# A change to a kernel

A Trainium2 kernel in raw Bass. Each change is traced through the code before it is run; then its result is given, and at the end why.

## The inputs

From the reference program:

~~~python
kernel_name = 'mk_gps_d2_gnn_r8_24d7ae'
~~~

The reference program's inputs, by name, type and shape:

~~~text
x: float32 [1250, 768]
src: int32 [40000]
dst: int32 [40000]
edge_weight: float32 [40000]
L0_gnn_W1: float32 [768, 768]
L0_gnn_a_src1: float32 [8, 96]
L0_gnn_a_dst1: float32 [8, 96]
L0_gnn_b1: float32 [768]
L0_gnn_W2: float32 [768, 768]
L0_gnn_a_src2: float32 [1, 768]
L0_gnn_a_dst2: float32 [1, 768]
L0_gnn_b2: float32 [768]
L0_mix_W_qkv: float32 [2304, 768]
L0_mix_W_proj: float32 [768, 768]
L0_mix_b_proj: float32 [768]
L0_ffn_Wg: float32 [768, 8]
L0_ffn_W1: float32 [8, 768, 384]
L0_ffn_b1: float32 [8, 384]
L0_ffn_W2: float32 [8, 384, 768]
L0_ffn_b2: float32 [8, 768]
L1_gnn_Wd: float32 [768, 24]
L1_gnn_bd: float32 [24]
L1_gnn_Wu: float32 [24, 768]
L1_gnn_bu: float32 [768]
L1_gnn_W1: float32 [768, 256]
L1_gnn_b1: float32 [256]
L1_gnn_W2: float32 [256, 768]
L1_gnn_b2: float32 [768]
L1_mix_w_qkv: float32 [768, 2304]
L1_mix_w_proj: float32 [768, 768]
L1_mix_ln_in_g: float32 [768]
L1_mix_ln_in_b: float32 [768]
L1_mix_ln_out_g: float32 [768]
L1_mix_ln_out_b: float32 [768]
L1_ffn_w1: float32 [256, 768, 16]
L1_ffn_w2: float32 [768, 256, 16]
~~~

## The kernel

This version passes the check below. Parts that the changes do not touch are left out, as marked.

~~~python
from contextlib import ExitStack
import concourse.bass as bass
from concourse import mybir
ALU = mybir.AluOpType
ACT = mybir.ActivationFunctionType
AXX = mybir.AxisListType.X
F32 = mybir.dt.float32
I32 = mybir.dt.int32
BF16 = mybir.dt.bfloat16
FP16 = mybir.dt.float16
STAGE = 99
NODES, D, EDGES = 1250, 768, 40000
P = 128
TILE = 125
NT = NODES // TILE
KT = D // P
HALF = D // 2
HEADS, HC = 8, D // 8
FH, FD = 12, 64
EXP, DF = 8, 384
# ... lines 21 to 43 left out
ERING = 3
NTAU = (2 * NODES + EXP * (TAU - 1)) // TAU
FULL = -(-NODES // TAU)
# ... lines 47 to 52 stand in the diff
    return (m - 58) // 2 if m % 2 == 0 and 58 <= m < 58 + 2 * NT else None
def make_plan():
    packets, pieces, last, place = {}, {}, {}, []
    ring, turn, fill = [[0, 1, 2, 3]], [0], [0] * 4
    def packet(*key, slot=None):
# ... lines 58 to 60 left out
        packets[key] = len(packets)
# ... lines 62 to 66 left out
    def used(*keys):
        for k in keys:
            last[k] = len(packets) - 1
# ... lines 70 to 72 left out
    def token_major(name, w0, w1):
        a, b = piece(*w0), piece(*w1)
        for i in range(NT):
            packet(name, i)
        used(a, b)
# ... lines 78 to 89 left out
    token_major("mk", ("mWk", 0), ("mWk", 1))
    ring[0] = [0, 1, 2]
    token_major("mv", ("mWv", 0), ("mWv", 1))
# ... lines 93 to 103 left out
    for m in range(HEADS * NT):
# ... lines 105 to 121 left out
    used(a, b)
    packet("al2", slot=3)
    a, b = piece("gW2", 0), piece("gW2", 1)
# ... lines 125 to 131 stand in the diff
        if j >= 1:
            packet("T", "xf", j - 1, slot=2)
        if j >= 2:
# ... lines 135 to 144 left out
    for q in range(2):
        packet("cwT", q)
# ... lines 147 to 174 left out
    token_major("vk", ("vWk", 0), ("vWk", 1))
# ... lines 176 to 204 left out
    return packets, pieces, last, place
def build(nc: bass.Bass, A, out):
    packets, pieces, last, packet_at = make_plan()
    with ExitStack() as ctx:
# ... lines 209 to 211 left out
        arena = ctx.enter_context(nc.sbuf_tensor("arena", [P, R_ACC + R_XT + R_CT + R_AA + R_H + R_WS], F32))
# ... lines 213 to 223 left out
        xT = xt_r[:, 0:KT * NODES].rearrange("p (k n) -> p k n", k=KT)
        H = h_r[0:TILE, 0:NT * D].rearrange("p (t d) -> p t d", t=NT)
# ... lines 226 to 293 left out
        qT = acc_r[:, 0:KT * NODES].rearrange("p (k n) -> p k n", k=KT)
        yT = xT
        tK = [ct_r[0:TILE, 6400:6400 + D], ws_r[0:TILE, 6912:6912 + D]]
# ... lines 297 to 302 left out
        yN = [ws_r[0:TILE, 2304 + D * b:2304 + D * b + D] for b in range(2)]
        H97 = h_r[0:TILE, 0:NT * HEADS * (HC + 1)].rearrange("p (t h c) -> p t h c", t=NT, h=HEADS)
        H769 = h_r[0:TILE, 0:NT * (D + 1)].rearrange("p (t c) -> p t c", t=NT)
        negA = aa_r[0:TILE, 0:6250].bitcast(BF16).rearrange("p (t n) -> p t n", t=NT)
        srow = [aa_r[:, 6250 + NODES * b:7500 + NODES * b] for b in range(2)]
# ... lines 308 to 310 left out
        AT = [aa_r[0:TILE, NODES * b:NODES * b + NODES] for b in range(AHEAD)]
        drow = [[aa_r[:, 5000 + 2500 * b + NODES * w:6250 + 2500 * b + NODES * w] for w in range(2)] for b in range(2)]
        e2 = [aa_r[0:TILE, 10000 + NODES * b:11250 + NODES * b] for b in range(2)]
        x2T = aa_r[:, 0:KT * NODES].rearrange("p (k n) -> p k n", k=KT)
        tX = [aa_r[0:TILE, 7500 + D * b:7500 + D * b + D] for b in range(2)]
        x2 = [aa_r[0:TILE, 9036 + D * b:9036 + D * b + D] for b in range(3)]
# ... lines 317 to 319 left out
        AT2 = [xt_r[0:TILE, NODES * i:NODES * i + NODES] for i in range(6)] + \
            [aa_r[0:TILE, 7500 + NODES * i:8750 + NODES * i] for i in range(4)]
        drow2 = [ws_r[:, 0:NODES], aa_r[:, 11250:12500]]
        e2b = [ct_r[0:TILE, 6400:6400 + NODES], AT2[8]]
        alS_d = nc.dram_tensor("al_src", (HEADS, NODES), F32).ap()
        gD_d = nc.dram_tensor("al_dst", (2, HEADS, NODES), F32).ap()
        alS2_d = nc.dram_tensor("al2_src", (1, NODES), F32).ap()
        gD2_d = nc.dram_tensor("al2_dst", (2, 1, NODES), F32).ap()
        ro = [0]
        def rcut(n):
            ro[0] += n
            assert ro[0] <= R_WS
            return ws_r[:, ro[0] - n:ro[0]]
        wg = rcut(KT * EXP).rearrange("p (k e) -> p k e", k=KT)
        pr, rank, cw, chosen, pref, posf, ptmp = (rcut(NT * EXP)[0:TILE].rearrange("p (t e) -> p t e", t=NT)
                                                  for _ in range(7))
        seen = rcut((NT + 1) * EXP)[0:TILE].rearrange("p (t e) -> p t e", t=NT + 1)
        above, tie = (rcut(EXP * EXP)[0:TILE].rearrange("p (e f) -> p e f", e=EXP) for _ in range(2))
# ... lines 338 to 343 stand in the diff
        ysloti = rcut(2 * NT)[0:TILE].bitcast(I32).rearrange("p (k t) -> p k t", k=2)
        share = rcut(2 * NT)[0:TILE].rearrange("p (k t) -> p k t", k=2)
        before = ws_r[:, 6912:7040]
# ... lines 347 to 351 left out
        full = rcut(EXP * FULL).rearrange("p (e n) -> p e n", e=EXP)
        ntau = rcut(EXP)
        sums = rcut(EXP * EXP).rearrange("p (e f) -> p e f", e=EXP)
        ends = rcut(EXP)
        begin = rcut(EXP)
        past = ws_r[:, 7214:7214 + NTAU * (EXP + 1)].rearrange("p (t e) -> p t e", t=NTAU)
        isexp = rcut(NTAU * EXP).rearrange("p (t e) -> p t e", t=NTAU)
        btmp = rcut(NTAU * EXP).rearrange("p (t e) -> p t e", t=NTAU)
        b1t = rcut(NTAU * 3).rearrange("p (t f) -> p t f", t=NTAU)
        eidf = rcut(NTAU)
# ... lines 362 to 369 stand in the diff
        w1s = [r[:, 0:2304].rearrange("p (k n) -> p k n", k=KT) for r in (aa_r[:, 0:4608], aa_r[:, 4608:9216], h_r)]
        w2s = [r[:, 2304:4608].rearrange("p (k n) -> p k n", k=3) for r in (aa_r[:, 0:4608], aa_r[:, 4608:9216], h_r)]
        xs2 = [aa_r[:, 9216 + D * n:9984 + D * n] for n in range(ERING)]
        xsT = [ct_r[:, D * n:D * n + D].rearrange("p (k n) -> p k n", k=KT) for n in range(2)]
        hTt = [ct_r[:, 1536 + HALF * n:1920 + HALF * n].rearrange("p (f n) -> p f n", f=3) for n in range(2)]
        yb = [ct_r[:, 4608 + D * n:4608 + D * n + D] for n in range(3)]
        back = [[H[:, t, :] for t in range(NT)],
                [aa_r[0:TILE, D * t:D * t + D] for t in range(NT)]]
        xs_d = nc.dram_tensor("xs_rows", (EXP * ROOM, D), F32).ap()
        y_d = nc.dram_tensor("y_rows", (NTAU * TAU, D), F32).ap()
        nmean = rcut(NT)[0:TILE]
# ... lines 381 to 383 left out
        wu = ws_r[0:RANK, 6380:6380 + D]
        wuT = ws_r[:, 7150:7150 + KT * (RANK + 1)].rearrange("p (k r) -> p k r", k=KT)
        WF = ws_r[0:RANK + 1, 7300:7300 + HID]
        uT = ct_r[0:RANK + 1, 5100:5100 + NODES]
        G1 = ct_r[0:TILE, 0:NT * HID].rearrange("p (t c) -> p t c", t=NT)
        G2 = ct_r[0:TILE, 5120:5120 + NT * HID].rearrange("p (t c) -> p t c", t=NT)
        agT = ct_r[:, 2560:2560 + 2 * NODES].rearrange("p (k n) -> p k n", k=2)
        vK = aa_r[0:TILE, 0:NT * D].rearrange("p (t d) -> p t d", t=NT)
        atT = aa_r[:, 5300:5300 + KT * NODES].rearrange("p (k n) -> p k n", k=KT)
        vWv = [h_r[:, 2304 * b:2304 * b + 2304] for b in range(2)]
        vWp0 = ct_r[:, 5376:7680]
        sq = ct_r[0:TILE, 0:D]
        kvrow = ct_r[0:TILE, D:2 * D]
        kvsum = ct_r[0:TILE, 2 * D:3 * D]
# ... lines 398 to 411 left out
        def halves(r):
            return [r[:, 4 * D * c:4 * D * c + 4 * D].rearrange("p (r o) -> p r o", r=4) for c in range(2)]
        def chunks(r, n):
            return [r[:, D * q:D * q + D] for q in range(n)]
# ... lines 416 to 418 left out
        packet_ready = sem("packet_ready")
        slot_free = [sem(f"slot_free{n}") for n in range(4)]
        piece_in = [sem(f"piece_in{n}") for n in range(3)]
        act_step = sem("act_step")
        dve_step = sem("dve_step")
        pool_step = sem("pool_step")
        events = {}
        def ev(name):
            if name not in events:
                events[name] = sem("ev_" + name)
            return events[name]
        def slot(g):
            return ps[:, packet_at[g][0], :]
# ... lines 432 to 442 left out
            def step(self, ins):
                ins.then_inc(self.semaphore, 1)
                self.n += 1
                return ins
            def settle(self):
                self.engine.wait_ge(self.semaphore, self.n)
        def take(engine, *key):
            g = packets[key]
            engine.wait_ge(packet_ready, g + 1)
# ... lines 452 to 454 left out
        def gone(engine, *key):
            g = packets[key]
# ... lines 457 to 460 left out
        def emptied(engine, *key):
            s, n = packet_at[packets[key]]
# ... lines 463 to 465 left out
        def _(sp):
            def load(dst, src, name):
                sp.dma_start(dst, src, allow_slow_non_contiguous=(name == "cols")).then_inc(ev(name), 16)
            sp.wait_ge(ev("raw_filled"), 1)
            for a, t in enumerate((A["src"], A["dst"], A["edge_weight"])):
                t = t.bitcast(F32) if a < 2 else t
                full = t[0:2 * P * P].rearrange("(r p e) -> p r e", r=2, p=P)
                load(raw[:, a, 0:2, :], full, "edges")
                load(raw[0:56, a, 2, :], t[2 * P * P:312 * P].rearrange("(p e) -> p e", p=56), "edges")
                load(raw[56:57, a, 2, 0:64], t[312 * P:EDGES].rearrange("(p e) -> p e", p=1), "edges")
            rows_x = A["x"].rearrange("(t p) d -> p t d", p=TILE)
            load(acc[0:120], rows_x[0:120], "x")
            load(acc[120:TILE], rows_x[120:TILE], "x")
            load(eb1, A["L0_ffn_b1"].rearrange("e (f p) -> p e f", p=P), "cols")
            load(bu_c, A["L1_gnn_bu"].rearrange("(k p) -> p k", p=P), "cols")
            load(bd_c[0:RANK], A["L1_gnn_bd"].rearrange("(k p) -> p k", p=RANK), "cols")
            for w, n in enumerate(("in_g", "in_b", "out_g", "out_b")):
                load(gb_c[:, w, :], A["L1_mix_ln_" + n].rearrange("(k p) -> p k", p=P), "cols")
            load(rowb[0:TILE], A["L0_gnn_b1"].partition_broadcast(TILE), "rowb")
            for w, n in enumerate(("src", "dst")):
                load(arow[w], A[f"L0_gnn_a_{n}1"].rearrange("h c -> (h c)").partition_broadcast(TILE), "arow")
            def square(t, lo):
                return t[:, lo:lo + HALF].rearrange("(k p) n -> p k n", p=P)
            WT = {"mWk": (A["mixT"], D), "mWv": (A["mixT"], 2 * D), "mWq": (A["mixT"], 0), "mWp": (A["projT"], 0),
                  "gW1": (A["L0_gnn_W1"], 0), "gW2": (A["L0_gnn_W2"], 0),
                  "vWq": (A["L1_mix_w_qkv"], 0), "vWk": (A["L1_mix_w_qkv"], D), "vWv": (A["L1_mix_w_qkv"], 2 * D),
                  "vWp": (A["L1_mix_w_proj"], 0)}
            order = sorted(pieces, key=pieces.get)
# ... lines 494 to 500 stand in the diff
                    dst, src = wslot[n % 3].rearrange("p (k n) -> p k n", k=KT), square(t, lo + HALF * key[1])
                elif name == "cW2":
                    dst = wslot[n % 3][:, 0:2 * D].rearrange("p (k n) -> p k n", k=2)
# ... lines 504 to 506 left out
            load(xs_d.rearrange("(p q) (c n) -> p (q c) n", p=P, c=3),
                 zero16.bitcast(F32).unsqueeze(1).broadcast_to([P, 3 * EXP * ROOM // P, 256]), "xs_zero")
            for key in order[0:3]:
# ... lines 510 to 514 left out
            load(w2f, A["L0_gnn_W2"].rearrange("(k p) n -> p k n", p=P), "w2f")
            sp.wait_ge(ev("deg_sum"), 1)
            for w, n in enumerate(("src", "dst")):
                load(a2row[:, w, :], A[f"L0_gnn_a_{n}2"].rearrange("h c -> (h c)").partition_broadcast(P), "w2f")
            for key in order[3:5]:
# ... lines 520 to 523 left out
            for key in order[5:10]:
                send(key)
            sp.wait_ge(packet_ready, packets["yv", NT - 1] + 1)
            load(acc[0:120], rows_x[0:120], "x_back")
            load(acc[120:TILE], rows_x[120:TILE], "x_back")
            sp.wait_ge(packet_ready, packets["T", "y", NT - 1] + 1)
            send(order[10])
            sp.wait_ge(ev("rowb_used"), 1)
            load(rowb[0:TILE], A["L0_mix_b_proj"].partition_broadcast(TILE), "rowb")
            send(order[11])
            sp.wait_ge(ev("spill_neg"), 32)
            load(negX[0:120], A["spill_n"][0:120], "neg_back")
            load(negX[120:TILE], A["spill_n"][120:TILE], "neg_back")
            sp.wait_ge(ev("rowb_used"), 2)
            load(rowb[0:TILE], A["L0_gnn_b2"].partition_broadcast(TILE), "rowb")
# ... lines 539 to 545 stand in the diff
                if t >= ERING:
                    sp.wait_ge(packet_ready, packets["sh", t - ERING, 2] + 1)
                sp.dma_start(w1s[t % ERING], A["L0_ffn_W1"][bass.ds(e, 1)].rearrange("e (k p) n -> p (e k) n", p=P))\
                    .then_inc(ev(f"w1_{t % ERING}"), 16)
                if t >= ERING:
                    sp.wait_ge(packet_ready, packets["so", t - ERING] + 1)
                sp.dma_start(w2s[t % ERING], A["L0_ffn_W2"][bass.ds(e, 1)].rearrange("e (k p) n -> p (e k) n", p=P))\
                    .then_inc(ev(f"w2_{t % ERING}"), 16)
            def dispatched(t):
                if t >= ERING:
                    sp.wait_ge(packet_ready, packets["sT", t - ERING] + 1)
# ... lines 557 to 567 left out
            load(wd, A["L1_gnn_Wd"].rearrange("(k p) r -> p k r", p=P), "wd")
            load(wu, A["L1_gnn_Wu"], "wd")
            load(w1c, A["L1_gnn_W1"].rearrange("(k p) n -> p k n", p=P), "wd")
            sp.wait_ge(ev("rowb_used"), 3)
            load(rowb[0:TILE, 0:HID], A["L1_gnn_b1"].partition_broadcast(TILE), "rowb")
            sp.wait_ge(ev("ln_x3"), NT)
            load(WA[0:120], A["spill_w"][0:120], "wa_back")
            load(WA[120:TILE], A["spill_w"][120:TILE], "wa_back")
            send(("cW2",))
            send(("vWk", 0))
            sp.wait_ge(packet_ready, packets["cg", NT - 1] + 1)
            send(("vWk", 1))
            sp.wait_ge(ev("rowb_used"), 4)
            load(rowb[0:TILE], A["L1_gnn_b2"].partition_broadcast(TILE), "rowb")
            sp.wait_ge(packet_ready, packets["T", "hin", NT - 1] + 1)
            for b in range(2):
                load(vWv[b].rearrange("p (k n) -> p k n", k=KT), square(A["L1_mix_w_qkv"], 2 * D + HALF * b), "vWv")
            sp.wait_ge(packet_ready, packets["cb", 1, 1] + 1)
            load(vWp0.rearrange("p (k n) -> p k n", k=KT), square(A["L1_mix_w_proj"], 0), "vWp0")
            for key in order:
                if key[0] in ("vWq", "vWp"):
                    send(key)
            def second(m):
                for c in range(2):
                    load(w2b[m][c], A["kw2"][4 * m:4 * m + 4, c * P:c * P + P].rearrange("r p o -> p r o"), f"kw2_{m}")
            for key in order:
                if key[0] == "kW1":
                    n = pieces[key]
                    if n >= 3:
                        if order[n - 3][0] == "kW1":
                            c, b = order[n - 3][1:]
                            sp.wait_ge(ev("s1_mm"), c * NCP + b * 8 + 8)
                        else:
                            sp.wait_ge(packet_ready, last[order[n - 3]] + 1)
# ... lines 602 to 606 left out
                    if key == ("kW1", 0, 0):
                        sp.wait_ge(packet_ready, packets["T", "x4", NT - 1] + 1)
                        second(0)
            def lone(q):
                load(w2c[2][q], A["kw2"][8 + q // 2, (q % 2) * P:(q % 2) * P + P, :], "kw2_2")
# ... lines 612 to 619 left out
            sp.wait_ge(packet_ready, packets["s1", 1, 1] + 1)
# ... lines 621 to 628 left out
        def _(pool):
# ... lines 630 to 667 left out
            for h in range(HEADS):
# ... lines 669 to 676 left out
            for h in range(HEADS):
                if h >= 2:
                    pool.wait_ge(ev("E_in"), (h - 1) * NT)
# ... lines 680 to 691 left out
            pool.wait_ge(packet_ready, packets["yv", NT - 1] + 1)
# ... lines 693 to 696 left out
                               allow_small_or_imprecise_dtypes=True))
            own.step(pool.iota(sizes, [[TAU, FULL]], base=0, channel_multiplier=0,
                               allow_small_or_imprecise_dtypes=True))
# ... lines 700 to 711 stand in the diff
                pool.wait_ge(ev("slots"), t + 1)
                for k in range(2):
                    pool.indirect_dma_start(out=xs_d, out_offset=bass.IndirectOffsetOnAxis(ap=sloti[:, k, t:t + 1], axis=0),
# ... lines 715 to 728 left out
        def _(pe):
            def take_slot(*key):
                g = packets[key]
                s, n = packet_at[g]
                if n >= 1:
                    pe.wait_ge(slot_free[s], n)
                return g
            def ready(ins):
                ins.then_inc(packet_ready, 1)
            def weights(*key):
                n = pieces[key]
                pe.wait_ge(piece_in[n % 3], arrived(n))
                return wslot[n % 3]
# ... lines 742 to 791 left out
            def transposes(s, src, event):
                for i in range(NT):
                    pe.wait_ge(ev(event), i + 1)
                    g = take_slot("T", s, i)
# ... lines 796 to 798 left out
                    ready(mm)
            def token_tile(name, i, xt, a, b):
                g = take_slot(name, i)
                for half, w in enumerate((a, b)):
                    w = w.rearrange("p (k n) -> p k n", k=KT)
                    for k in range(KT):
                        mm = pe.matmul(slot(g)[0:TILE, 512 * half:512 * half + HALF],
                                       xt[:, k, i * TILE:i * TILE + TILE], w[:, k, :],
                                       start=(k == 0), stop=(k == KT - 1))
                ready(mm)
            def token_major(name, xt, w0, w1, after=None):
                a, b = weights(*w0), weights(*w1)
                for i in range(NT):
                    if after:
                        emptied(pe, "T", after, i)
                    token_tile(name, i, xt, a, b)
            def columns(g, n, rows, terms):
                lo, w = COLS[n]
                for b in range(2):
                    for t, (stat, mov) in enumerate(terms):
# ... lines 819 to 822 left out
            def turned_rows(key, n, *cols):
                g = take_slot(*key)
                for q, c in enumerate(cols):
                    mm = pe.transpose(slot(g)[0:n, 512 * q:512 * q + TILE], c, ident[0:TILE, 0:TILE])
                ready(mm)
            a, b = weights("gW1", 0), weights("gW1", 1)
            for i in range(NT + 1):
                if i < NT:
                    pe.wait_ge(ev("ln_xn"), i + 1)
                    g = take_slot("T", "xn", i)
# ... lines 833 to 835 left out
                    ready(mm)
                if i >= 1:
                    emptied(pe, "T", "xn", i - 1)
                    token_tile("h1", i - 1, xT, a, b)
            pe.wait_ge(ev("deg_sum"), 1)
            g = take_slot("deg")
# ... lines 842 to 844 left out
            ready(mm)
            pe.wait_ge(ev("al"), 1)
            turned_rows(("alT", 1), NT * HEADS, alS.rearrange("p t h -> p (t h)"))
            for j in range(NT):
                for q in range(3):
                    g = take_slot("neg", j, q)
                    n = 4 if q < 2 else 2
                    o16 = slot(g)[0:TILE, 0:252].bitcast(FP16)
                    for i in range(n):
# ... lines 854 to 860 stand in the diff
                    mm = pe.matmul(slot(g)[:, 512 * (p // 3) + 129 * (p % 3):512 * (p // 3) + 129 * (p % 3) + 129],
                                   mK[:, i, p * P:p * P + P], mV[i % 2][:, p, :],
                                   start=(i == 0 and p % 3 == 0), stop=(i == NT - 1), skip_group_check=True)
                return mm
            a, b = weights("mWv", 0), weights("mWv", 1)
            token_tile("mv", 0, xT, a, b)
            kv = take_slot("mP")
            for i in range(1, NT):
                token_tile("mv", i, xT, a, b)
                if i == 1:
                    emptied(pe, "mk", NT - 1)
                products(i - 1, kv).then_inc(ev("mv_used"), 1)
            ready(products(NT - 1, kv))
            def query(u):
                p, n = u // 2, u % 2
                w = weights("mWq", p // 3).rearrange("p (k n) -> p k n", k=KT)
                g = take_slot("mq", u)
                ready(columns(g, n, P, [(w[:, k, (p % 3) * P:(p % 3) * P + P], xT[:, k, :]) for k in range(KT)]))
            def value(i):
                g = take_slot("yv", i)
# ... lines 881 to 884 left out
                ready(mm)
            def turn_value(i):
                pe.wait_ge(ev("ln_y"), i + 1)
                g = take_slot("T", "y", i)
# ... lines 889 to 891 left out
                ready(mm)
            query(0)
            pe.wait_ge(ev("gD"), 1)
            turned_rows(("gT", 1), NT * HEADS, gD1.rearrange("p t h -> p (t h)"), gD2.rearrange("p t h -> p (t h)"))
            query(1)
            query(2)
            for m in range(HEADS * NT):
                h, i = m // NT, m % NT
                if i == 0:
                    g = take_slot("agg", h)
# ... lines 902 to 908 left out
                else:
                    ready(mm)
# ... lines 911 to 921 left out
            a, b = weights("mWp", 0), weights("mWp", 1)
            emptied(pe, "T", "y", 0)
            token_tile("mo", 0, yT, a, b)
            emptied(pe, "T", "y", 1)
            token_tile("mo", 1, yT, a, b)
            al2 = take_slot("al2")
# ... lines 928 to 934 left out
            for i in range(NT):
                pe.wait_ge(ev("ln_x2"), i + 1)
                g = take_slot("T", "x2", i)
# ... lines 938 to 940 left out
                ready(mm)
                if i + 2 < NT:
                    emptied(pe, "T", "y", i + 2)
                    token_tile("mo", i + 2, yT, a, b)
                if i >= 1:
                    attention2(i - 1)
            ready(attention2(NT - 1))
            pe.wait_ge(ev("al"), 2)
            turned_rows(("alT", 2), NT, alS[:, :, 0])
# ... lines 950 to 956 stand in the diff
                pe.wait_ge(ev("ln_xf"), i + 1)
                g = take_slot("T", "xf", i)
                for k in range(KT):
                    o = slot(g)[:, 512 * (k // 3) + TILE * (k % 3):512 * (k // 3) + TILE * (k % 3) + TILE]
                    mm = pe.transpose(o, xf[:, i, k * P:k * P + P], ident[0:TILE, 0:TILE])
                ready(mm)
            def logit(i):
                emptied(pe, "T", "xf", i)
                g = take_slot("logit", i)
# ... lines 966 to 968 left out
                ready(mm)
            ones = onesc[0:TILE].broadcast_to([TILE, P])
            def prefix(i):
                pe.wait_ge(ev("chosen"), i + 1)
                g = take_slot("prefix", i)
                pe.matmul(slot(g)[0:TILE, 0:EXP], before[0:TILE, 0:TILE], chosen[:, i, :], start=True, stop=False)
                ready(pe.matmul(slot(g)[0:TILE, 0:EXP], ones[:, 0:TILE], seen[:, i, :], start=False, stop=True))
            pe.wait_ge(ev("A_in"), HEADS * NT + NT)
            for i in range(NT):
                emptied(pe, "h2", i)
            pe.wait_ge(ev("wg"), 16)
            pe.wait_ge(ev("tables"), 1)
            for j in range(NT):
                g = take_slot("agg2", j)
                for b, (lo, w) in enumerate(((0, 385), (385, 384))):
# ... lines 984 to 992 left out
                ready(mm)
# ... lines 994 to 997 left out
            g = take_slot("counts")
            pe.matmul(slot(g)[:, 0:EXP], ones, seen[:, NT - 1, :], start=True, stop=False)
            ready(pe.matmul(slot(g)[:, 0:EXP], ones, chosen[:, NT - 1, :], start=False, stop=True))
            pe.wait_ge(ev("b2m"), 16)
            for q in range(2):
                pe.wait_ge(ev("cw_in"), 5 * q + 5)
                g = take_slot("cwT", q)
# ... lines 1005 to 1007 left out
                ready(mm)
                emptied(pe, "cwT", q)
                for i in range(5 * q, 5 * q + 5):
                    g = take_slot("bo", i)
                    for b in range(2):
                        mm = pe.matmul(slot(g)[0:TILE, 512 * b:512 * b + HALF], cwT[:, i * TILE:i * TILE + TILE],
                                       b2m[:, b * HALF:b * HALF + HALF], start=True, stop=True)
                    ready(mm)
            def turned(t):
                pe.wait_ge(ev(f"xs_{t % ERING}"), 16 * (t // ERING + 1))
                g = take_slot("sT", t)
# ... lines 1019 to 1021 left out
                ready(mm)
            turned(0)
            for t in range(NTAU):
                pe.wait_ge(ev(f"w1_{t % ERING}"), 16 * (t // ERING + 1))
                emptied(pe, "sT", t)
                for f in range(3):
                    g = take_slot("sh", t, f)
# ... lines 1029 to 1031 left out
                    ready(mm)
# ... lines 1033 to 1037 left out
                g = take_slot("so", t)
                for b in range(2):
                    for f in range(3):
                        mm = pe.matmul(slot(g)[:, 512 * b:512 * b + HALF], hTt[t % 2][:, f, :],
                                       w2s[t % ERING][:, f, b * HALF:b * HALF + HALF], start=(f == 0), stop=(f == 2))
                ready(mm)
            pe.wait_ge(ev("wd"), 48)
            g = take_slot("wuT")
            for k in range(KT):
                mm = pe.transpose(slot(g)[:, RANK * k:RANK * k + RANK], wu[:, k * P:k * P + P], ident[0:RANK, 0:RANK])
            ready(mm)
            pe.wait_ge(ev("wu_turned"), 1)
            g = take_slot("F")
            for k in range(KT):
                mm = pe.matmul(slot(g)[0:RANK + 1, 0:HID], wuT[:, k, :], w1c[:, k, :], start=(k == 0), stop=(k == KT - 1))
            ready(mm)
            def down(n):
                for i in range(NT if n else 5):
                    emptied(pe, "T", "x3", i)
                g = take_slot("ad", n)
                ready(columns(g, n, RANK, [(wd[:, k, :], xT[:, k, :]) for k in range(KT)]))
            def turn(s, i, rows):
                pe.wait_ge(ev("ln_" + s), i + 1)
                g = take_slot("T", s, i)
# ... lines 1062 to 1064 left out
                ready(mm)
# ... lines 1066 to 1072 left out
            for i in range(NT):
                if i == 4:
                    emptied(pe, "ad", 1)
                g = take_slot("cg", i)
# ... lines 1077 to 1168 left out
        def _(act):
            own = Tally(act, act_step)
            def leave(g, dst, src, func=ACT.Copy, **kw):
                give(act.activation(dst, src, func, **kw), g)
# ... lines 1173 to 1204 left out
            def turned_tile(s, i, dst):
                g = take(act, "T", s, i)
                leave(g, dst[:, :, i * TILE:i * TILE + TILE].rearrange("p (b k) n -> p b k n", b=2),
                      banks(g, 375).rearrange("p b (k n) -> p b k n", k=3))
            def transposed(s):
                for i in range(NT):
                    turned_tile(s, i, xT)
            def turned_out(dst, n, *key):
                g = take(act, *key)
                leave(g, dst, banks(g, TILE)[0:n])
# ... lines 1215 to 1218 left out
            for i in range(NT):
# ... lines 1220 to 1222 left out
                if i == 0:
                    turned_tile("xn", 0, xT)
                if i + 1 < NT:
                    turned_tile("xn", i + 1, xT)
                g = take(act, "h1", i)
                leave(g, H97[:, i, :, 0:HC].rearrange("p (b h) c -> p b h c", b=2),
                      banks(g, HALF)[0:TILE].rearrange("p b (h c) -> p b h c", h=4))
# ... lines 1230 to 1233 left out
            leave(g, rowsT, slot(g)[0:NT * HEADS, 0:TILE])
            for i in range(NT):
                g = take(act, "mk", i)
                if i >= 2:
                    emptied(act, "mk", i - 2)
                act.activation(tK[i % 2].rearrange("p (b n) -> p b n", b=2),
                               banks(g, HALF)[0:TILE], ACT.Exp).then_inc(ev("exp_in"), 1)
            for i in range(NT):
# ... lines 1242 to 1244 left out
                leave(g, mV[i % 2][:, :, 0:P].rearrange("p (b k) c -> p b k c", b=2),
                      banks(g, HALF)[0:TILE].rearrange("p b (k c) -> p b k c", k=3))
            def query(u):
                g = take(act, "mq", u)
                if u == 0:
                    emptied(act, "mk", NT - 1)
                    emptied(act, "mk", NT - 2)
# ... lines 1252 to 1257 left out
            def exponentials(m):
# ... lines 1259 to 1262 left out
                if f >= 0:
                    if f % NT == NT - 1:
                        act.wait_ge(packet_ready, packets["agg", f // NT] + 1)
# ... lines 1266 to 1271 left out
                act.activation(e2[m % 2], d[1][0:TILE], ACT.Exp, bias=alS2[:, i, h:h + 1]).then_inc(ev("E_in"), 1)
            query(0)
            turned_out(gT, NT * HEADS, "gT", 1)
# ... lines 1275 to 1279 left out
            for m in range(HEADS * NT):
                if m + AHEAD < HEADS * NT:
# ... lines 1282 to 1287 left out
            def elu(i):
# ... lines 1289 to 1291 left out
                act.activation(tX[i % 2].rearrange("p (h c) -> p h c", h=HEADS), H97[:, i, :, 0:HC], ACT.Exp)\
# ... lines 1293 to 1300 left out
            def exponentials2(i):
                first, second = drow2[0][0:TILE], drow2[1][0:TILE]
                if i == 0:
                    act.wait_ge(ev("drow_2"), 32)
                if i >= 2:
                    act.wait_ge(ev("M_in"), i if i >= 8 else i - 1)
                buf = e2b[i % 2 if i < 8 else 0]
                if i < NT - 1:
                    own.step(act.activation(AT2[i], first, ACT.Exp, bias=alS[:, i, 0:1]))
                    act.activation(buf, second, ACT.Exp, bias=alS2[:, i, 0:1]).then_inc(ev("E_in"), 1)
                else:
                    own.step(act.activation(buf, second, ACT.Exp, bias=alS2[:, i, 0:1]))
                    own.settle()
                    act.activation(AT2[i], first, ACT.Exp, bias=alS[:, i, 0:1]).then_inc(ev("E_in"), 1)
            g = take(act, "alT", 2)
            leave(g, rowsT[0:NT], slot(g)[0:NT, 0:TILE])
# ... lines 1317 to 1327 stand in the diff
                      banks(g, 375).rearrange("p b (k n) -> p b k n", k=3))
                emptied(act, "logit", i)
                act.activation(pr[:, i, :], pr[:, i, :], ACT.Exp, accum_out=rsum[:, i:i + 1]).then_inc(ev("pexp"), 1)
# ... lines 1331 to 1335 left out
            def turned(t):
                g = take(act, "sT", t)
                leave(g, xsT[t % 2].rearrange("p (b k) n -> p b k n", b=2),
# ... lines 1339 to 1346 stand in the diff
                for f in range(3):
                    g = take(act, "sh", t, f)
                    leave(g, hTt[t % 2][:, f, :], slot(g)[:, 0:TAU], ACT.Relu, bias=b1t[:, t, f:f + 1])
                if t + 1 < NTAU:
                    turned(t + 1)
            def low_rank(n):
                g = take(act, "ad", n)
                lo, w = COLS[n]
                leave(g, uT[0:RANK, lo:lo + 2 * w].rearrange("p (b n) -> p b n", b=2), banks(g, w)[0:RANK],
# ... lines 1356 to 1362 left out
            for i in range(NT):
                if i + 1 < NT:
                    normalised(i + 1)
                turned_tile("x3", i, xT)
# ... lines 1367 to 1381 left out
            for i in range(NT):
                turned_affine("hin", i, xT, 0)
            for f in range(2):
                for n in range(2):
                    g = take(act, "cb", f, n)
                    lo, w = COLS[n]
                    leave(g, agT[:, f, lo:lo + 2 * w].rearrange("p (b n) -> p b n", b=2), banks(g, w))
            def squared(g, norm, i):
                return act.activation(sq.rearrange("p (b n) -> p b n", b=2), banks(g, HALF)[0:TILE],
                                      ACT.Square, accum_out=norm[:, i:i + 1])
            for i in range(NT):
# ... lines 1393 to 1395 left out
                leave(g, vK[:, i, :].rearrange("p (b n) -> p b n", b=2), banks(g, HALF)[0:TILE])
# ... lines 1397 to 1405 left out
            leave(g, kvrow.rearrange("p (b n) -> p b n", b=2), banks(g, HALF)[0:TILE])
# ... lines 1407 to 1412 left out
            for i in range(NT):
                if i < 2:
                    turned_affine("at", NT - 2 + i, atT, 2)
                else:
                    turned_tile("x4", i - 2, xT)
                root_of(i)
            turned_tile("x4", NT - 2, xT)
            turned_tile("x4", NT - 1, xT)
            gone(act, "T", "x4", NT - 1)
            act.wait_ge(ev("consts"), 1)
            for q in range(KT * 4):
# ... lines 1424 to 1426 left out
                own.step(act.activation(kw_[e], xT[:, c, :], ACT.Abs, bias=centre[:, 6 + r:7 + r],
# ... lines 1428 to 1439 left out
            for n in range(2):
                g = take(act, "s1", 0, n)
                lo, w = COLS[n]
                leave(g, h1T[:, 0, lo:lo + 2 * w].rearrange("p (b n) -> p b n", b=2), banks(g, w),
                      ACT.Copy, scale=-1.0 / 6.0)
# ... lines 1445 to 1466 left out
        def _(dve):
# ... lines 1468 to 1553 left out
            def statistics(i, src):
                for c in range(2):
                    own.step(dve.bn_stats(st[:, i, c, :], src[:, i, c * HALF:c * HALF + HALF]))
                own.settle()
                chain(dve.bn_aggr(mv[:, i, :], st[:, i].rearrange("p c s -> p (c s)")))
                dve.tensor_scalar(stdv[:, i:i + 1], mv[:, i, 1:2], LN_EPS, None, ALU.add).then_inc(ev("var"), 1)
# ... lines 1560 to 1566 stand in the diff
                    sources(b % 2, b * SPREAD, b, (b - 1) * SPREAD)
                    if b >= 2:
                        add_block(b - 2, b - 2)
                    spotted(b % 2, lambda u: spot_of[:, b * SPREAD + u:b * SPREAD + u + 1])
                with dve.Fori(1, NB // 4) as bp:
                    for s in range(4):
                        b = bp * 4 + s
                        sources(s % 2, b * SPREAD, b, b * SPREAD - SPREAD)
                        add_block((s + 2) % 4, b - 2)
# ... lines 1576 to 1586 stand in the diff
                        b = bp * 4 + s
                        with dve.Fori(0, CHUNKS) as ch:
                            n = b * CHUNKS + ch
# ... lines 1590 to 1597 left out
            def layer_norm(s, src, dst, free=None):
                for i in range(NT):
                    for c in range(2):
                        own.step(dve.bn_stats(st[:, i, c, :], src[:, i, c * HALF:c * HALF + HALF]))
# ... lines 1602 to 1621 left out
            def add_packet(i, *key, scalar=1.0):
                g = take(dve, *key)
                give(dve.scalar_tensor_tensor(out=two(acc[:, i, :]), in0=banks(g, HALF)[0:TILE], scalar=scalar,
# ... lines 1625 to 1629 left out
            def add_bias_row():
                bias_row()
                dve.tensor_tensor(acc, acc, rowb[0:TILE].unsqueeze(1).broadcast_to([TILE, NT, D]), ALU.add)\
# ... lines 1633 to 1646 left out
            def logits(i):
                for w in range(2):
                    own.step(dve.tensor_tensor(prod[:, w, :].rearrange("p (h c) -> p h c", h=HEADS), H97[:, i, :, 0:HC],
                                               arow[w].rearrange("p (h c) -> p h c", h=HEADS), ALU.mult))
                own.settle()
                for w, al in enumerate((alS, alD)):
                    own.step(dve.tensor_reduce(al[:, i, :], prod[:, w, :].rearrange("p (h c) -> p h c", h=HEADS),
# ... lines 1654 to 1670 left out
            def weigh(m):
                dve.wait_ge(ev("E_in"), m + 1)
                a = AT[m % AHEAD]
                chain(dve.tensor_tensor(a, a, e2[m % 2], ALU.max))
                dve.scalar_tensor_tensor(out=a, in0=a, scalar=1.0, in1=CT[:, m % NT, 0:NODES],
                                         op0=ALU.min, op1=ALU.mult).then_inc(ev("A_in"), 1)
            dve.wait_ge(ev("arow"), 32)
            for i in range(NT):
# ... lines 1679 to 1682 left out
                if 1 <= i < 5:
# ... lines 1684 to 1686 left out
                    ins = dve.tensor_tensor(WA[:, 0:n, :], WA[:, 0:n, :], WA[:, lo:lo + n, :], ALU.add)
# ... lines 1688 to 1691 left out
            slopes(HEADS)
# ... lines 1693 to 1766 left out
            def aggregate(h):
# ... lines 1768 to 1772 left out
                for b in range(2):
                    ins = dve.tensor_tensor(H97[:, 5 * b:5 * b + 5, h, 0:HC], v[:, b, :, 0:HC],
# ... lines 1775 to 1853 left out
            for i in range(NT):
                dve.wait_ge(ev("E_in"), HEADS * NT + i + 1)
# ... lines 1856 to 2017 left out
            for i in range(NT):
# ... lines 2019 to 2025 left out
                if i >= 1:
                    ins = dve.tensor_tensor(kvsum, vK[:, 0, :] if i == 1 else kvsum, vK[:, i, :], ALU.add)
# ... lines 2028 to 2123 left out
    arrays, A = {}, {}
# ... lines 2125 to 2129 left out
        A[n] = nc.dram_tensor(f"in_{n}_dram", a.shape, _mybir.dt.from_np(a.dtype), kind="ExternalInput").ap()
# ... lines 2131 to 2136 left out
~~~

## The check

Each version is built for the chip and then run in the instruction-level simulator with its race detector on. The run must end, and the outputs must be finite and agree with the reference within bounds. A version can fail by a data race, a semaphore race, a deadlock, NaN or inf, wrong values, a read of memory that it has not written, or a refusal by the build. The simulator fills memory that was never written with NaN and refuses most reads of bytes that still belong to an earlier tile.

## Change 1, to the kernel above

~~~diff
--- before.py
+++ after.py
@@ -47,6 +47,7 @@
 ROOM = FULL * TAU
 AHEAD = 4
 QUERIES = 2 * KT
+SHIFTED = 3
 def query_at(m):
     return 3 + (m - 5) // 6 if m % 6 == 5 and m < 5 + 6 * (QUERIES - 3) else None
 def value_at(m):
@@ -125,7 +126,7 @@
     packet("alT", 2)
     for i in range(NT):
         packet("h2", i)
-        if i == 2:
+        if i == SHIFTED:
             packet("gT", 2)
     used(a, b)
     for j in range(NT):
@@ -338,6 +339,7 @@
         rsum = rcut(NT)[0:TILE]
         rmax = rcut(NT)[0:TILE]
         csum = rcut(NT)[0:TILE]
+        csum0 = rcut(1)
         slotf = rcut(2 * NT)[0:TILE].rearrange("p (k t) -> p k t", k=2)
         sloti = rcut(2 * NT)[0:TILE].bitcast(I32).rearrange("p (k t) -> p k t", k=2)
         yslotf = rcut(2 * NT)[0:TILE].rearrange("p (k t) -> p k t", k=2)
@@ -362,8 +364,8 @@
         eidi = rcut(NTAU).bitcast(I32)
         rowf = rcut(NTAU)
         rowi = rcut(NTAU).bitcast(I32)
-        cwT = rcut(NODES)[0:EXP]
-        b2m = rcut(D)[0:EXP]
+        cwT = rcut(NODES)
+        b2m = rcut(D)
         assert ro[0] <= 4700
         xf = ct_r[0:TILE, 0:NT * D].rearrange("p (t d) -> p t d", t=NT)
         xfT = [aa_r[:, 750 * n:750 * n + 750].rearrange("p (k n) -> p k n", k=KT) for n in range(2)]
@@ -494,7 +496,10 @@
             def send(key):
                 n = pieces[key]
                 if n >= 3:
-                    sp.wait_ge(packet_ready, last[order[n - 3]] + 1)
+                    if order[n - 3] == ("mWk", 0):
+                        sp.wait_ge(ev("mk_half"), 1)
+                    else:
+                        sp.wait_ge(packet_ready, last[order[n - 3]] + 1)
                 name = key[0]
                 if name in WT:
                     t, lo = WT[name]
@@ -539,7 +544,8 @@
             sp.wait_ge(packet_ready, packets["h2", NT - 1] + 1)
             sp.wait_ge(ev("E_in"), (HEADS + 1) * NT)
             load(wg, A["L0_ffn_Wg"].rearrange("(k p) e -> p k e", p=P), "wg")
-            load(b2m, A["L0_ffn_b2"], "b2m")
+            sp.wait_ge(ev("choice_zero"), 1)
+            load(b2m[0:EXP], A["L0_ffn_b2"], "b2m")
             sp.wait_ge(packet_ready, packets["agg2", NT - 1] + 1)
             def expert(t):
                 e = sp.value_load(eidi[0:1, t:t + 1], min_val=0, max_val=EXP - 1)
@@ -700,12 +706,17 @@
             own.step(pool.iota(taus, [[1, NTAU]], base=0, channel_multiplier=0,
                                allow_small_or_imprecise_dtypes=True))
             own.step(pool.memset(past[:, :, 0:1], 1.0))
+            pool.wait_ge(packet_ready, packets["h2", NT - 1] + 1)
+            pool.wait_ge(ev("E_in"), (HEADS + 1) * NT)
+            own.step(pool.memset(cwT, 0.0))
+            own.step(pool.memset(b2m, 0.0))
             own.settle()
             own.step(pool.affine_select(out=before, in_=before, compare_op=ALU.is_gt, fill=0.0, base=0,
                                         pattern=[[1, P]], channel_multiplier=-1))
             own.step(pool.affine_select(out=under, in_=under, compare_op=ALU.is_gt, fill=0.0, base=0,
                                         pattern=[[1, EXP], [-1, EXP]], channel_multiplier=0))
             own.settle()
+            pool.memset(csum0, 0.0).then_inc(ev("choice_zero"), 1)
             pool.affine_select(out=upto, in_=upto, compare_op=ALU.is_ge, fill=0.0, base=0,
                                pattern=[[1, EXP], [-1, EXP]], channel_multiplier=0).then_inc(ev("tables"), 1)
             for t in range(NT):
@@ -854,7 +865,21 @@
                         mm = pe.transpose(o16[:, i * 126:i * 126 + TILE],
                                           CT[:, 4 * q + i, j * TILE:j * TILE + TILE], ident16[0:TILE, 0:TILE])
                     ready(mm)
-            token_major("mk", xT, ("mWk", 0), ("mWk", 1))
+            a, b = weights("mWk", 0), weights("mWk", 1)
+            for i in range(NT - 2):
+                token_tile("mk", i, xT, a, b)
+            pair = [take_slot("mk", i) for i in (NT - 2, NT - 1)]
+            for half, w in enumerate((a, b)):
+                w = w.rearrange("p (k n) -> p k n", k=KT)
+                for g, i in zip(pair, (NT - 2, NT - 1)):
+                    for k in range(KT):
+                        mm = pe.matmul(slot(g)[0:TILE, 512 * half:512 * half + HALF],
+                                       xT[:, k, i * TILE:i * TILE + TILE], w[:, k, :],
+                                       start=(k == 0), stop=(k == KT - 1))
+                    if half == 1:
+                        ready(mm)
+                if half == 0:
+                    mm.then_inc(ev("mk_half"), 1)
             def products(i, g):
                 emptied(pe, "mv", i)
                 for p in range(KT):
@@ -950,7 +975,7 @@
             a, b = weights("gW2", 0), weights("gW2", 1)
             for i in range(NT):
                 token_tile("h2", i, x2T, a, b)
-                if i == 2:
+                if i == SHIFTED:
                     pe.wait_ge(ev("gD"), 2)
                     turned_rows(("gT", 2), NT, gD1[:, :, 0], gD2[:, :, 0])
             def turn_input(i):
@@ -1317,11 +1342,11 @@
             for i in range(NT):
                 g = take(act, "h2", i)
                 leave(g, H769[:, i, 0:D].rearrange("p (b n) -> p b n", b=2), banks(g, HALF)[0:TILE])
-                if i == 2:
+                if i == SHIFTED:
                     turned_out(gT[0:NT], NT, "gT", 2)
-                if 4 <= i < 9:
-                    exponentials2(2 * (i - 4))
-                    exponentials2(2 * (i - 4) + 1)
+                if 5 <= i:
+                    exponentials2(2 * (i - 5))
+                    exponentials2(2 * (i - 5) + 1)
             def gate(i):
                 g = take(act, "T", "xf", i)
                 leave(g, xfT[i % 2].rearrange("p (b k) n -> p b k n", b=2),
@@ -1339,8 +1364,8 @@
                       banks(g, HALF).rearrange("p b (k n) -> p b k n", k=3))
             for q in range(2):
                 g = take(act, "cwT", q)
-                own.step(act.activation(cwT[:, 5 * q * TILE:5 * q * TILE + 3 * TILE], slot(g)[0:EXP, 0:3 * TILE], ACT.Copy))
-                leave(g, cwT[:, (5 * q + 3) * TILE:(5 * q + 5) * TILE], slot(g)[0:EXP, 512:512 + 2 * TILE])
+                own.step(act.activation(cwT[0:EXP, 5 * q * TILE:5 * q * TILE + 3 * TILE], slot(g)[0:EXP, 0:3 * TILE], ACT.Copy))
+                leave(g, cwT[0:EXP, (5 * q + 3) * TILE:(5 * q + 5) * TILE], slot(g)[0:EXP, 512:512 + 2 * TILE])
             turned(0)
             act.wait_ge(ev("b1t"), 1)
             for t in range(NTAU):
@@ -1560,7 +1585,6 @@
                 norms[0] += 1
                 return norms[0]
             dve.wait_ge(ev("cleared"), 1)
-            dve.wait_ge(ev("x"), 32)
             steps = own.n
             with dve.If(flag == 0):
                 for b in range(4):
@@ -1576,11 +1600,13 @@
                         spotted(s % 2, lambda u: spot_of[:, bass.ds(b * SPREAD + u, 1)])
                 dve.wait_ge(ev("tiles_done"), (NB - 1) * SPREAD + CREDIT)
                 add_block((NB - 2) % 4, NB - 2)
+                dve.wait_ge(ev("x"), 32)
                 counted = [statistics(0, acc), statistics(1, acc)]
                 dve.wait_ge(ev("tiles_done"), NB * SPREAD + CREDIT)
                 add_block((NB - 1) % 4, NB - 1)
             own.n, norms[0] = steps, 0
             with dve.Else():
+                dve.wait_ge(ev("x"), 32)
                 counted = [statistics(0, acc), statistics(1, acc)]
                 with dve.Fori(0, NB // 4) as bp:
                     for s in range(4):
~~~

### Trace

1. The hunks in order.
- `SHIFTED = 3`: packet ("gT", 2) follows ("h2", 3) in the plan, on PE and on ACT.
- `csum0 = rcut(1)`: one more column of `ws_r`; later cuts move by one.
- `cwT`, `b2m`: 128 partitions instead of EXP = 8.
- `send`: the piece after ("mWk", 0) in its weight slot waits on `mk_half`.
- SP: the `b2m[0:EXP]` load waits on `choice_zero`.
- Pool: two waits, memsets of `cwT`, `b2m`, `csum0`; increment of `choice_zero`.
- PE: "mk" tiles 8 and 9 interleaved by half; `mk_half`.
- ACT: `exponentials2` starts at i = 5; `cwT` copies write `[0:EXP]`.
- DVE: the wait on `ev("x")` moves into both branches.

2. Packet order. PE and the plan agree: h2 0..3, gT, h2 4..9. ACT at i = 3 takes h2 3, then gT. Can the ring block? PE's gT needs a slot freed from an earlier h2 packet, which ACT leaves before it takes gT. The wait `ev("gD")` ≥ 2 on PE now comes one tile later, so it can only be met more easily.

3. `exponentials2` trips. Before: i = 4..8 gave pairs (0,1)..(8,9). After: i = 5 gives (0,1), i = 7 gives (4,5), i = 9 gives (8,9). All ten still run, so `E_in` reaches (8+1)·10 = 90. In both versions gT comes two tiles ahead of the first call. `AT2[6..9]` lie at `aa_r` 7500 and above, past `x2T` (0:7500). The waits `drow_2` and `M_in` inside the function are untouched. `drow_2` cannot depend on a later h2 tile than before, since the calls only move later. Nothing new waits on ACT here.

4. The "mk" pair on PE. The ring is [0,1,2,3] while "mk" is planned, so tiles 8 and 9 get different slots, last used by tiles 4 and 5. Both `take_slot` waits come first. They need the consumers to free tiles 4 and 5, whose `ready` is already attached to earlier matmuls; no cycle. Each half writes its own bank (columns 0:384 and 512:896), with `start` at k = 0, so four groups in four banks. In half 0, no `ready` is issued, and the last matmul (tile 9, k = 5) carries only `mk_half`. In half 1, `ready` fires for tile 8 and then tile 9, in packet order, giving the same count of ten.

5. The earlier `send`. Before, the overwrite of the ("mWk", 0) slot waited for packet mk 9. Now it waits `mk_half` ≥ 1. Are all readers of `a` done? They are tiles 0..7 and half 0 of tiles 8 and 9, all matmuls at or before the one that increments. The Trainium skill, "TensorE: Matmul & The Clock Gate", states that matmuls start and end in program order, so that one increment covers them. The half-1 matmuls read `b`, another `wslot`. `tK[1]` is `ws_r` 6912:7680, past three slots of 2304 = 6912. The `piece_in` increment lines are left out; the slot's previous piece was waited on by PE in `weights` before `mk_half` fires, so two loads are not in flight on one semaphore.

6. Space. The column counts of `cwT` and `b2m` do not change; the total grows by 1 against `assert ro[0] <= 4700`. TAU is left out, so the sum cannot be formed. `csum0` is written once and never read.

7. The new memsets: who used those bytes last? The `rcut` region starts at `ws_r` 0 and ends at 4700 or below. It overlaps `wslot`, `yN` (2304:3840) and `drow2[0]` (0:1250). Pool waits for `packet_ready` past ("h2", 9), so PE's reads of the gW2 pieces have ended. It also waits `E_in` ≥ 90. The last increment sits on the i = 9 activation that reads `first`, which is `drow2[0]`. These are the two waits SP already takes before loading `wg` and `b2m` into the same region. The load `send(order[...])` of gW2 was waited on by PE through `piece_in`, so it is ordered through `packet_ready`. The later pieces ("cW2") are sent after `ln_x3`.

8. A contrary sign: `pool.iota(taus)` and `pool.memset(past[:, :, 0:1])` ran before these waits. `past` is at 7214 and above; the definitions of `sizes`, `taus`, `under` and `upto` are left out. They keep their place in the stream, so they need no further check.

9. Can the new Pool waits deadlock? Pool now stalls until h2 9 and `E_in` = 90. These need `gD` ≥ 2, `drow_2` ≥ 32 and `M_in`. If Pool issued the `drow_2` loads after line 711, there would be a cycle. Pool's printed lines after the new waits, the `choice_zero` and `tables` increments and the `slots` loop of the expert stage among them, issue no `drow` load. SP's printed lines 524 to 545 hold no `drow` load, but lines 520 to 523, 557 to 567, 693 to 696 and 715 to 728 are left out. On PE, `wait_ge(ev("tables"), 1)` stands after all h2 packets and `A_in` ≥ 90, so it follows what Pool waits for. No printed line closes a cycle.

10. Order after the memsets. `own.settle()` waits for both memsets to complete. Two `affine_select`s and a second settle follow, and then `memset(csum0)` increments `choice_zero`. SP waits on it and loads rows 0:8 of `b2m`, so the write follows the zeroing. ACT's copies into `cwT[0:EXP]` take packet ("cwT", q). PE issues that packet after `tables` ≥ 1 and `b2m` ≥ 16, both downstream of the memsets. `csum0` may overlay `drow2[0]`; its memset comes after the `E_in` wait. It could still be in flight only beside the `upto` select, which touches other bytes.

11. The "bo" matmul. `cwT[:, i*125:...]` is now [128, 125] and `b2m[:, ...]` is [128, 384]; both contract over 128 partitions from partition 0. Rows 8..127 are 0 × 0, so the sum is unchanged and finite. The output is [125, 384] fp32 in one bank. For i = 9 the columns are 1125:1250, written at q = 1. Memset on SBUF is legal for GpSimd.

12. The moved `x` wait. Between the old place and the new, the If branch runs `sources`, `spotted` and `add_block`, whose bodies are left out. The printed first read of `acc` is `statistics(0, acc)`, which now has `wait_ge(ev("x"), 32)` directly before it in each branch. Two loads of 16 each make 32, the full count, so no partial sum meets it. It is a plain wait and leaves `own.n` alone.

13. Weighing. No printed line shows a race, a cycle or an unwritten read. The riskiest new access is the pair of 128-partition memsets into aliased `ws_r`, closed by the waits on ("h2", 9) and `E_in` ≥ 90. Next is the early weight overwrite, closed by `mm.then_inc(ev("mk_half"), 1)`. The open points lie in omitted lines: the space assert, two more semaphores, and the edge helpers. The version is expected to pass.

Verdict before the run: it passes the check (chance of passing: 77 in 100).

### Result

The version passed the check.

## Why change 1 passed

A near version failed with a data race:

~~~text
RaceCondition: Single-core race (core 0)
WRITE(arena) without proper synchronization with prior op READ(arena) which is Activation instruction #926, but this WRITE is only synchronized with Activation instructions through #910.
Prior Instruction I-10662 : ACT Activation wait:S[ev_M_in]>=8 out=[dt.float32@arena_set+32860:[[51100, 125], [1, 1250]]] in=[dt.float32@arena_set+43420:[[51100, 125], [1, 1250]], dt.float32@small_set+1184:[[2080, 125], [1, 1]], 1, 0] func=ActivationFunctionType.Exp  update:S[act_step]++1
Current Instruction I-1193 :  PL Memset wait:S[pool_step]>=34 out=[dt.float32@arena_set+44274:[[51100, 128], [1, 1]]] mode=Const constant=0  update:S[ev_choice_zero]++1
~~~

From that version to this one:

~~~diff
--- before.py
+++ after.py
@@ -708,4 +708,5 @@
             own.step(pool.memset(past[:, :, 0:1], 1.0))
             pool.wait_ge(packet_ready, packets["h2", NT - 1] + 1)
+            pool.wait_ge(ev("E_in"), (HEADS + 1) * NT)
             own.step(pool.memset(cwT, 0.0))
             own.step(pool.memset(b2m, 0.0))
~~~

The change adds Pool writes into `ws_r` through `rcut`: `pool.memset(cwT, 0.0)`, `pool.memset(b2m, 0.0)` and `pool.memset(csum0, 0.0)`. The first cuts lie over `drow2[0] = ws_r[:, 0:NODES]`, which ACT reads as `first` in `exponentials2`.

The near version lacked `pool.wait_ge(ev("E_in"), (HEADS + 1) * NT)`. In its message I-1193 is the one-column memset that updates `ev_choice_zero`, so `csum0`, at `arena_set+44274`. I-10662 is an Exp behind `ev_M_in>=8` that reads 1250 columns from `arena_set+43420`. The difference is 854, inside those columns; the cuts before `csum0` give 48 + 560 + 88 + 128 + 30 = 854. The reader updates `act_step`, which fits `own.step(act.activation(AT2[i], first, ...))` at i = 8.

The rule, from the code: the wait on `packet_ready` past ("h2", 9) counts PE's matmuls, and `exponentials2(8)` and `exponentials2(9)` follow ACT's take of that packet, so it cannot cover them. The message agrees: the write is synchronized through #910, the read is #926. `E_in` reaches 90 on the i = 9 activation of `first`, which follows `own.settle()` and so all earlier `own.step` reads.

The passing kernel had the same alias for `wg`, at column 0, guarded by SP's identical `E_in` wait. An unordered zero in `drow2[0]` could alter an exponential on a chip; not run.

The trace in hindsight. Step 7 decided it: it found the overlap with `drow2[0]` and closed it with `E_in` ≥ 90. Step 10 named `csum0` without its column, 854.

Step 3 does not follow in "`drow_2` cannot depend on a later h2 tile than before": moving the calls says nothing of the loads that increment `drow_2`. Those lines are left out, and packet ("gT", 2) now follows ("h2", 3) instead of ("h2", 2), so whatever waits on it depends on a later tile.

Step 10 is false in "in flight only beside the `upto` select": SP's `wg` load and the work after `E_in` = 90 also run unordered with it, on other printed columns.

Steps 4, 5, 6, 8, 9 and 12 rested on left-out lines. The pass settles the space assert, the semaphore count, the Pool cycle and, on the branch that ran, the edge helpers for the simulator.

To carry over. When a change adds a write into a cut of a region that earlier stages alias, add up its column offset, list each other engine or DMA that last read or wrote those columns, and check that the writer waits on a semaphore that is incremented by that access itself or, for an engine, by a later compute instruction or a drain of that engine, or on one that another engine increments after it has itself waited for that read or write. A wait on another engine's progress count does not cover that read unless the other engine had itself waited for it before its increment.
